# A change to a kernel

A Trainium2 kernel in Tile for eight cores. Each change is traced through the code before it is run; then its result is given, and at the end why.

## The reference

~~~python
import numpy as np
import jax
import jax.numpy as jnp
def _softmax(x, axis=-1):
    return jax.nn.softmax(x, axis=axis)
def _gelu(x):
    return jax.nn.gelu(x, approximate=True)
def _silu(x):
    return jax.nn.silu(x)
def _sigmoid(x):
    return jax.nn.sigmoid(x)
def _layernorm(x, axis=-1, eps=1e-05):
    m = jnp.mean(x, axis=axis, keepdims=True)
    v = jnp.var(x, axis=axis, keepdims=True)
    return (x - m) / jnp.sqrt(v + eps)
def _scatter_add(tgt, idx, src, axis=0):
    return tgt.at[idx].add(src)
def _segment_sum(src, seg, n):
    return jax.ops.segment_sum(src, seg, n)
kernel_name = 'mk_macaron_d1_jaxref_r8_0481f6'
def setup_float32(seed: int=0):
    np.random.seed(seed)
    _w = jnp.asarray
    def _L0_attn_setup():
        import jax, jax.numpy as jnp
        import numpy as np
        key = jax.random.key(0)
        ks = jax.random.split(key, 6)
        B_, S, D, N = (8, 512, 128, 16)
        return {'x': jax.random.normal(ks[0], (B_, S, D), dtype=jnp.float32), 'A': jax.random.normal(ks[1], (N, N), dtype=jnp.float32), 'B': jax.random.normal(ks[2], (D, N), dtype=jnp.float32), 'C': jax.random.normal(ks[3], (N, D), dtype=jnp.float32), 'W_out': jax.random.normal(ks[4], (D, D), dtype=jnp.float32) * 0.02, 'b_out': jax.random.normal(ks[5], (D,), dtype=jnp.float32) * 0.02}
    _L0_attn_in = _L0_attn_setup()
    def _L0_ffn_setup():
        import jax, jax.numpy as jnp
        import numpy as np
        D_IN, D_HID = (128, 512)
        def _ternary(key, shape):
            return jax.random.randint(key, shape, -1, 2).astype(jnp.float32)
        def _tlin(x, w, s):
            return jnp.einsum('bsi,oi->bso', x, w) * s
        key = jax.random.key(0)
        ks = jax.random.split(key, 12)
        inv = lambda fan: 1.0 / np.sqrt(fan).astype(np.float32)
        return {'x': jax.random.normal(ks[0], (4, 256, D_IN), dtype=jnp.float32), 'w1_w': _ternary(ks[1], (D_HID, D_IN)), 'w1_s': jax.random.uniform(ks[2], (D_HID,), dtype=jnp.float32) * inv(D_IN), 'w2_w': _ternary(ks[3], (D_HID, D_IN)), 'w2_s': jax.random.uniform(ks[4], (D_HID,), dtype=jnp.float32) * inv(D_IN), 'h1_w': _ternary(ks[5], (D_HID, D_HID)), 'h1_s': jax.random.uniform(ks[6], (D_HID,), dtype=jnp.float32) * inv(D_HID), 'h2_w': _ternary(ks[7], (D_HID, D_HID)), 'h2_s': jax.random.uniform(ks[8], (D_HID,), dtype=jnp.float32) * inv(D_HID), 'w3_w': _ternary(ks[9], (D_IN, D_HID)), 'w3_s': jax.random.uniform(ks[10], (D_IN,), dtype=jnp.float32) * inv(D_HID)}
    _L0_ffn_in = _L0_ffn_setup()
    _d = {'L0_attn_x': _L0_attn_in['x'], 'L0_attn_A': _L0_attn_in['A'], 'L0_attn_B': _L0_attn_in['B'], 'L0_attn_C': _L0_attn_in['C'], 'L0_attn_W_out': _L0_attn_in['W_out'], 'L0_attn_b_out': _L0_attn_in['b_out'], 'L0_ffn_w1_w': _L0_ffn_in['w1_w'], 'L0_ffn_w1_s': _L0_ffn_in['w1_s'], 'L0_ffn_w2_w': _L0_ffn_in['w2_w'], 'L0_ffn_w2_s': _L0_ffn_in['w2_s'], 'L0_ffn_h1_w': _L0_ffn_in['h1_w'], 'L0_ffn_h1_s': _L0_ffn_in['h1_s'], 'L0_ffn_h2_w': _L0_ffn_in['h2_w'], 'L0_ffn_h2_s': _L0_ffn_in['h2_s'], 'L0_ffn_w3_w': _L0_ffn_in['w3_w'], 'L0_ffn_w3_s': _L0_ffn_in['w3_s']}
    _x0 = _d['L0_attn_x']
    _d['L0_attn_x'] = jax.random.normal(jax.random.fold_in(jax.random.key(0), 1), (8, 512, 128), dtype=_x0.dtype)
    del _x0
    return _d
def reference_float32(L0_attn_x, L0_attn_A, L0_attn_B, L0_attn_C, L0_attn_W_out, L0_attn_b_out, L0_ffn_w1_w, L0_ffn_w1_s, L0_ffn_w2_w, L0_ffn_w2_s, L0_ffn_h1_w, L0_ffn_h1_s, L0_ffn_h2_w, L0_ffn_h2_s, L0_ffn_w3_w, L0_ffn_w3_s):
    def _L0_attn_ref(x, A, B, C, W_out, b_out):
        import jax, jax.numpy as jnp
        import numpy as np
        xB = jnp.einsum('bsd,dn->sbn', x, B)
        h0 = jnp.zeros((x.shape[0], A.shape[0]), dtype=x.dtype)
        def step(h, xb_t):
            h = jnp.tanh(xb_t + h @ A.T)
            return (h, h)
        _, hs = jax.lax.scan(step, h0, xB)
        y = jnp.einsum('sbn,nd->bsd', hs, C)
        return y @ W_out.T + b_out
    def _L0_ffn_ref(x, w1_w, w1_s, w2_w, w2_s, h1_w, h1_s, h2_w, h2_s, w3_w, w3_s):
        import jax, jax.numpy as jnp
        import numpy as np
        D_IN, D_HID = (128, 512)
        def _ternary(key, shape):
            return jax.random.randint(key, shape, -1, 2).astype(jnp.float32)
        def _tlin(x, w, s):
            return jnp.einsum('bsi,oi->bso', x, w) * s
        h = jax.nn.silu(_tlin(x, w1_w, w1_s)) * _tlin(x, w2_w, w2_s)
        h = jax.nn.gelu(_tlin(h, h1_w, h1_s), approximate=False)
        h = jax.nn.gelu(_tlin(h, h2_w, h2_s), approximate=False)
        return _tlin(h, w3_w, w3_s)
    x = L0_attn_x
    x = x + 0.5 * _L0_ffn_ref(_layernorm(x, axis=-1), L0_ffn_w1_w, L0_ffn_w1_s, L0_ffn_w2_w, L0_ffn_w2_s, L0_ffn_h1_w, L0_ffn_h1_s, L0_ffn_h2_w, L0_ffn_h2_s, L0_ffn_w3_w, L0_ffn_w3_s)
    x = x + _L0_attn_ref(_layernorm(x, axis=-1), L0_attn_A, L0_attn_B, L0_attn_C, L0_attn_W_out, L0_attn_b_out)
    x = x + 0.5 * _L0_ffn_ref(_layernorm(x, axis=-1), L0_ffn_w1_w, L0_ffn_w1_s, L0_ffn_w2_w, L0_ffn_w2_s, L0_ffn_h1_w, L0_ffn_h1_s, L0_ffn_h2_w, L0_ffn_h2_s, L0_ffn_w3_w, L0_ffn_w3_s)
    return x
_drawn_inputs = setup_float32
def setup_float32(seed=0):
    import zlib
    import numpy as np
    out = dict(_drawn_inputs(seed))
    spreads = {}
    factors = {}
    for name, (base, spread) in spreads.items():
        noise = np.random.default_rng([zlib.crc32(name.encode()), seed]).standard_normal(out[name].shape)
        drawn = base * np.exp(spread * noise) if base else spread * noise
        out[name] = jnp.asarray(drawn.astype(out[name].dtype))
    for name, factor in factors.items():
        out[name] = (out[name] * factor).astype(out[name].dtype)
    return out
def setup_inputs():
    return {k: jnp.asarray(v).astype(jnp.bfloat16) for k, v in setup_float32(0).items()}
def reference(**inputs):
    out = reference_float32(**{k: v.astype(jnp.float32) for k, v in inputs.items()})
    return jax.tree.map(lambda v: v.astype(jnp.bfloat16), out)
~~~

## The kernel

This version passes the check below.

~~~python
import concourse.bass as bass
from concourse import mybir
F32 = mybir.dt.float32
BF = mybir.dt.bfloat16
ACT = mybir.ActivationFunctionType
ALU = mybir.AluOpType
D = 128
S = 512
N = 16
L = 32
K = S // L
TR = 4
NT = L // TR
TT = K * TR
EPS = 1e-5
BIAS = 32
class Op:
    def __init__(self, eng, dur, fn, deps=(), prio=0.0, rel=0.0, alloc=None, frees=(), scan=False):
        self.eng, self.dur, self.fn, self.deps = eng, dur, fn, [d for d in deps if d is not None]
        self.prio, self.rel, self.alloc, self.frees, self.scan = prio, rel, alloc, frees, scan
        self.start = None
class Bank:
    def __init__(self, cls):
        self.cls, self.idx, self.users = cls, None, 0
WAIT = {"pe": 0.02, "act": 0.10, "dve": 0.12, "pool": 0.10}
LAT = {"pe": 0.20, "act": 0.175, "dve": 0.145, "pool": 0.08}
def place(ops, banks):
    free = {e: 0.0 for e in LAT}
    pools = {c: [(0.0, b) for b in bs] for c, bs in banks.items()}
    for o in ops:
        o.left = sum(1 for d in o.deps if d.start is None)
        o.kids = []
        for bk in o.frees:
            bk.users += 1
    for o in ops:
        for d in o.deps:
            d.kids.append(o)
    ready = [o for o in ops if o.left == 0]
    done = []
    def at(o):
        t = o.rel
        for d in o.deps:
            lat = 0.0 if (d.eng == o.eng == "pe") else LAT[d.eng]
            t = max(t, d.start + d.dur + lat)
        return t
    for o in ready:
        o.at = at(o)
    while ready:
        guard = {}
        for o in ready:
            if o.scan:
                t = max(o.at, free[o.eng])
                guard[o.eng] = min(guard.get(o.eng, 1e9), t)
                if o.eng == "pe":
                    guard["act"] = min(guard.get("act", 1e9), t + o.dur + LAT["pe"])
                else:
                    guard["pe"] = min(guard.get("pe", 1e9), t + o.dur + LAT["act"])
        cand = []
        for o in ready:
            t = max(o.at, free[o.eng])
            if o.alloc is not None:
                p = pools[o.alloc.cls]
                if not p:
                    continue
                t = max(t, min(p)[0])
            g = guard.get(o.eng)
            if not o.scan and g is not None and t < g + 0.064 and t + o.dur > g + 0.005:
                t = g + (0.064 if o.eng == "act" else 0.012)
            cand.append((t, o.prio, o))
        t, _, o = min(cand, key=lambda c: c[:2])
        t, _, o = min((c for c in cand if c[2].eng == o.eng and c[0] <= t + WAIT[o.eng]), key=lambda c: (c[1], c[0]))
        o.start = t
        free[o.eng] = t + o.dur
        if o.alloc is not None:
            p = pools[o.alloc.cls]
            m = min(p)
            p.remove(m)
            o.alloc.idx = m[1]
        for bk in o.frees:
            bk.users -= 1
            bk.end = max(getattr(bk, "end", 0.0), t + o.dur + LAT[o.eng])
            if bk.users == 0:
                pools[bk.cls].append((bk.end, bk.idx))
        ready.remove(o)
        done.append(o)
        for k in o.kids:
            k.left -= 1
            if k.left == 0:
                k.at = at(k)
                ready.append(k)
    assert len(done) == len(ops)
    return sorted(done, key=lambda o: o.start)
def input_shard_spec():
    return {"L0_attn_x": (("core_a", "core_b", "hbm"), None, None)}
def kernel(tc, ins, outs):
    nc = tc.nc
    x = ins["L0_attn_x"]
    out = outs[0]
    with tc.sbuf_pool(name="const", bufs=1) as cp, \
         tc.tile_pool(name="dr", bufs=1, space=bass.MemoryType.DRAM) as dp, \
         tc.psum_pool(name="ps", bufs=1) as pp:
        xs = cp.tile([128, NT // 2, D], BF, name="xs")
        xr = x[0].rearrange("(k m j) d -> k m j d", k=K, m=NT // 2)
        def load_x(m, eng):
            eng.dma_start(out=xs[:, m, :], in_=xr[:, m])
        def nat_tile(name, rows_per):
            w = ins[name]
            return cp.tile([128, rows_per, w.shape[1]], BF, name=name + "_n")
        def load_nat(name, eng, rows_per):
            t = nat_tile(name, rows_per)
            eng.dma_start(out=t[:], in_=ins[name][:, :].rearrange("(p b) i -> p b i", b=rows_per))
            return t
        def load_s(name, eng, b):
            s = ins[name]
            t = cp.tile([128, b], BF, name=name + "_n")
            eng.dma_start(out=t[:], in_=s[:].rearrange("(p b) -> p b", b=b))
            return t
        ones = cp.tile([128, 128], BF, name="ones")
        ident = cp.tile([128, 128], BF, name="ident")
        mhalf = cp.tile([128, 8], F32, name="mhalf")
        warm = cp.tile([128, 1], F32, name="warm")
        wrm = cp.tile([128, 512], BF, name="wrm")
        An = cp.tile([128, 128], BF, name="An")
        Cn = cp.tile([128, D], BF, name="Cn")
        Wo = cp.tile([D, D], BF, name="Wo")
        Cp = cp.tile([128, D], BF, name="Cp")
        BT = cp.tile([128, 128], BF, name="BT")
        hsA = cp.tile([128, NT, 2, K, TR], BF, name="hsA")
        hw = cp.tile([128, NT, K, TR], BF, name="hw")
        st0 = cp.tile([128, K + 1], BF, name="st0")
        st1 = cp.tile([128, K + 1], BF, name="st1")
        xnzA = cp.tile([128, NT, D], BF, name="xnzA")
        xnz = [xnzA[:, g, :] for g in range(NT)]
        hqA = cp.tile([128, 2 * NT, 5, TT], BF, name="hqA")
        ET = mybir.EngineType
        with tc.manual_schedule(engines={ET.DVE, ET.Activation, ET.Pool, ET.SP}):
            nc.vector.memset(wrm[:], 1.0)
            nc.gpsimd.memset(ones[:], 1.0)
            nc.vector.memset(mhalf[:], -0.5)
            load_x(0, nc.sync)
            w1s = load_s("L0_ffn_w1_s", nc.scalar, 4)
            w1n = load_nat("L0_ffn_w1_w", nc.sync, 4)
            w2s = load_s("L0_ffn_w2_s", nc.scalar, 4)
            w2n = load_nat("L0_ffn_w2_w", nc.sync, 4)
            nc.gpsimd.affine_select(out=ident[:], in_=ones[:], pattern=[[-1, 128]], base=0, channel_multiplier=1,
                                    compare_op=ALU.is_equal, fill=0.0)
            load_x(1, nc.scalar)
            h1n = load_nat("L0_ffn_h1_w", nc.sync, 4)
            nc.scalar.activation(warm[:], mhalf[:, 0:1], ACT.Gelu)
            h1s = load_s("L0_ffn_h1_s", nc.gpsimd, 4)
            h2s = load_s("L0_ffn_h2_s", nc.gpsimd, 4)
            w3s = load_s("L0_ffn_w3_s", nc.gpsimd, 1)
            h2n = load_nat("L0_ffn_h2_w", nc.sync, 4)
            load_x(2, nc.sync)
            w3n = load_nat("L0_ffn_w3_w", nc.sync, 1)
            load_x(3, nc.sync)
            for t in [An, BT, Cn, Cp, hw, st0, st1, xnzA]:
                nc.vector.memset(t[:], 0.0)
            hqp = hqA[:].rearrange("p (i h) b t -> p h i b t", h=2)
            for h in range(2):
                nc.vector.memset(hqp[:, h, :, 4 * (1 - h), :], 0.0)
            nc.sync.dma_start(out=BT[:, 0:N], in_=ins["L0_attn_B"][:, :])
            nc.sync.dma_start(out=An[0:N, 0:N], in_=ins["L0_attn_A"][:, :])
            nc.sync.dma_start(out=Cn[0:N, :], in_=ins["L0_attn_C"][:, :])
            nc.sync.dma_start(out=Wo[:], in_=ins["L0_attn_W_out"][:, :])
            nc.sync.dma_start(out=Cp[BIAS:BIAS + 1, :], in_=ins["L0_attn_b_out"][:].rearrange("(o d) -> o d", o=1))
        bank = [pp.tile([128, 512], F32, name=f"bank{i}") for i in range(8)]
        for i in range(9):
            nc.tensor.matmul(bank[7][:], lhsT=wrm[:, 0:128], rhs=wrm[:], start=True, stop=True)
        perm = ident[:].rearrange("p (k h r) -> p h k r", k=K, h=2)
        permc = cp.tile([128, 2, K, TR], BF, name="permc")
        AT = cp.tile([128, 128], BF, name="AT")
        CT = cp.tile([D, 128], BF, name="CT")
        WoT = cp.tile([D, D], BF, name="WoT")
        x1 = cp.tile([128, NT // 2, D], F32, name="x1")
        xnT = cp.tile([D, NT, TT], BF, name="xnT")
        xT1 = cp.tile([D, NT // 2, 2, K, TR], BF, name="xT1")
        xT2 = cp.tile([D, NT, TT], BF, name="xT2")
        x2 = cp.tile([128, NT // 2, D], F32, name="x2")
        WT = {n: cp.tile([128, c, b, 128], BF, name=n + "T")
              for n, c, b in (("w1", 1, 4), ("w2", 1, 4), ("h1", 4, 4), ("h2", 4, 4), ("w3", 4, 1))}
        ops = []
        T0 = 8.8
        def op(eng, dur, fn, deps=(), prio=0.0, rel=0.0, **kw):
            o = Op(eng, dur, fn, deps, prio, max(0.0, rel - T0), **kw)
            ops.append(o)
            return o
        def v(bk, *shape):
            t = bank[bk.idx]
            n = 1
            for d_ in shape:
                n *= d_
            ap = t[:, 0:n]
            if len(shape) == 2:
                return ap.rearrange("p (a b) -> p a b", a=shape[0])
            if len(shape) == 3:
                return ap.rearrange("p (a b c) -> p a b c", a=shape[0], b=shape[1])
            return ap
        MM = 0.033
        idr = 11.3
        def scale(sc, nb, name, rel, prio, extra=1.0):
            scf = cp.tile([128, nb], F32, name=name + "_sf")
            return scf, op("dve", 0.071, lambda: nc.vector.tensor_scalar(scf[:], sc[:], extra, None, ALU.mult),
                           rel=rel, prio=prio)
        def diags(scf, dep, nb, name, eng, prio):
            ds = []
            for b in range(nb):
                d = cp.tile([128, 128], BF, name=f"{name}_d{b}")
                e = nc.vector if eng == "dve" else nc.gpsimd
                ds.append((d, op(eng, 0.163 if eng == "dve" else 0.574,
                                 lambda d=d, b=b: e.tensor_scalar(d[:], ident[:], scf[:, b:b + 1], None, ALU.mult),
                                 [dep], prio, idr)))
            return ds
        def prep(n, nat, ds, cs, cls, act, rel, prio):
            t = WT[n]
            nin, nb = t.shape[1], t.shape[2]
            bk = Bank(cls)
            mm = []
            for i, c in enumerate(cs):
                for b in range(nb):
                    src = nat[:, b, :].rearrange("p (q c) -> p c q", c=nin)[:, c, :]
                    mm.append(op("pe", 0.066,
                                 lambda i=i, b=b, src=src: nc.tensor.matmul(v(bk, len(cs), nb, 128)[:, i, b, :], lhsT=src,
                                                                            rhs=ds[b][0][:], start=True, stop=True),
                                 [ds[b][1]] + mm[-1:], prio, rel, alloc=None if mm else bk))
            dst = t[:, cs[0]:cs[-1] + 1]
            if act:
                return op("act", 0.478, lambda: nc.scalar.copy(out=dst, in_=v(bk, len(cs), nb, 128)), mm, prio, frees=[bk])
            return op("dve", 0.598, lambda: nc.vector.tensor_copy(out=dst, in_=v(bk, len(cs), nb, 128)), mm, prio,
                      frees=[bk])
        ohs = op("pool", 1.0, lambda: nc.gpsimd.tensor_copy(
            out=hsA[:].rearrange("p g h k r -> p (g h k r)"), in_=ident[:, BIAS:BIAS + 1].to_broadcast([128, NT * 2 * TT])),
            [], 70, idr)
        def stats(src, sl, deps, prio, name, rel=0.0):
            st = cp.tile([128, 6], F32, name="st_" + name)
            mv = cp.tile([128, 2], F32, name="mv_" + name)
            rs = cp.tile([128, 1], F32, name="rs_" + name)
            o = op("dve", 0.2, lambda: nc.vector.bn_stats(out=st[sl, :], in_=src()), deps, prio, rel)
            o = op("dve", 0.075, lambda: nc.vector.bn_aggr(out=mv[sl, :], in_=st[sl, :]), [o], prio)
            o = op("dve", 0.069, lambda: nc.vector.tensor_scalar(mv[sl, 1:2], mv[sl, 1:2], EPS, None, ALU.add), [o], prio)
            o = op("pool", 0.505, lambda: nc.gpsimd.tensor_tensor(rs[sl, :], mv[sl, 1:2], mhalf[sl, 0:1], ALU.pow), [o],
                   prio)
            return mv, rs, o
        def ln_pair(m, prio, rel):
            mv, rs, o = stats(lambda: xs[:, m, :], slice(0, 128), [], prio, f"p{m}", rel)
            xn = cp.tile([128, D], BF, name=f"xnp{m}")
            bk = Bank("zt")
            o = op("dve", 0.223, lambda: nc.vector.tensor_scalar(xn[:], xs[:, m, :], mv[:, 0:1], rs[:], ALU.subtract,
                                                                 ALU.mult), [o], prio)
            o = op("pe", 0.066, lambda: nc.tensor.matmul(v(bk, 2, K, TR), lhsT=xn[:], rhs=perm, start=True, stop=True),
                   [o], prio, idr, alloc=bk)
            return op("act", 0.158, lambda: nc.scalar.copy(out=xT1[:, m], in_=v(bk, 2, K, TR)), [o], prio, frees=[bk])
        def rows(gs):
            return slice((gs[0] % 2) * TT, (gs[-1] % 2) * TT + TT)
        def lnT(src, gs, dst, deps, prio, name, frees=(), psum=True):
            sl, n = rows(gs), len(gs)
            xn = xnz[gs[0]] if n == 1 else cp.tile([128, D], BF, name="xn_" + name)
            mv, rs, o = stats(src, sl, deps, prio, name)
            bk = Bank("zt")
            no = op("dve", 0.319 if psum else 0.256,
                    lambda: nc.vector.tensor_scalar(xn[sl, :], src(), mv[sl, 0:1], rs[sl, :], ALU.subtract, ALU.mult),
                    [o], prio, frees=frees)
            o = op("pe", n * MM, lambda: nc.tensor.matmul(v(bk, n * TT), lhsT=xn[:, :], rhs=ident[:, sl], start=True,
                                                          stop=True), [no], prio, alloc=bk)
            o = op("act", 0.05 + n * 0.054, lambda: nc.scalar.copy(out=dst, in_=v(bk, n * TT)), [o], prio, frees=[bk])
            return no, o
        def hidden(wname, wdeps, h, hdeps, dst, n, prio):
            bk = Bank("h")
            mm = []
            for b in range(4):
                for c in range(4):
                    mm.append(op("pe", n * MM, lambda b=b, c=c: nc.tensor.matmul(
                        v(bk, 4, n * TT)[:, b, :], lhsT=WT[wname][:, c, b, :], rhs=h[:, c, :], start=(c == 0),
                        stop=(c == 3)), hdeps + [wdeps[c]] + mm[-1:], prio, alloc=None if mm else bk))
            res = []
            for q in range(n):
                w = 4 // n
                res.append(op("act", 0.264, lambda q=q, w=w: nc.scalar.activation(
                    dst[:, q * w:q * w + w, :], v(bk, 4, n * TT)[:, q * w:q * w + w, :], ACT.Gelu),
                    mm, prio, frees=[bk]))
            return res
        def ffn(gs, i, xT, xdep, pr, res=None):
            n = len(gs)
            w = n * TT
            prio = pr[0]
            if n == 1:
                ab = [Bank("ab")] * 2
                va = lambda: v(ab[0], 2, 4, w)[:, 0]
                vb = lambda: v(ab[0], 2, 4, w)[:, 1]
            else:
                ab = [Bank("ab"), Bank("ab")]
                va = lambda: v(ab[0], 4, w)
                vb = lambda: v(ab[1], 4, w)
            mms = []
            for j, vv in ((0, va), (1, vb)):
                mm = []
                for b in range(4):
                    first = not mm and (j == 0 or n == 2)
                    mm.append(op("pe", n * MM, lambda j=j, b=b, vv=vv: nc.tensor.matmul(
                        vv()[:, b, :], lhsT=WT["w1" if j == 0 else "w2"][:, 0, b, :], rhs=xT, start=True, stop=True),
                        [xdep, (wd1, wd2)[j]] + (mm[-1:] or (mms[0][-1:] if mms else [])), prio,
                        alloc=ab[j] if first else None))
                mms.append(mm)
            th = cp.tile([128, 4, w], F32, name=f"th{i}")
            u = cp.tile([128, 4, w], F32, name=f"u{i}")
            h = cp.tile([128, 4, w], BF, name=f"h{i}")
            hg = cp.tile([128, 4, w], BF, name=f"hg{i}")
            k = 4 // n
            ths = [op("act", 0.264, lambda q=q: nc.scalar.activation(
                th[:, q * k:q * k + k, :], va()[:, q * k:q * k + k, :], ACT.Tanh, scale=0.5),
                mms[0] + (mms[1] if n == 1 else []), prio) for q in range(n)]
            o = op("dve", 0.068 + 0.267 * n, lambda: nc.vector.scalar_tensor_tensor(u[:], th[:], 1.0, va(), ALU.add, ALU.mult),
                   ths, prio, frees=[ab[0]])
            o = op("dve", 0.068 + 0.267 * n, lambda: nc.vector.tensor_tensor(h[:], u[:], vb(), ALU.mult), [o] + mms[1], prio,
                   frees=[ab[1]])
            prio = pr[1]
            o = hidden("h1", wdh1, h, [o], hg[:], n, prio)
            prio = pr[2]
            if n == 1:
                t = hqA[:, gs[0] + (0 if res is not None else NT)]
                hp = gs[0] % 2
                dst = t[:, hp:hp + 4, :]
                lhs = lambda c: t[:, c:c + 2, :].rearrange("p a b -> p (a b)")
            else:
                hq = cp.tile([128, 4, w], BF, name=f"hq{i}")
                dst = hq[:]
                lhs = lambda c: hq[:, c, :]
            o = hidden("h2", wdh2, hg, o, dst, n, prio)
            prio = pr[3]
            z = Bank("zt")
            last = None
            if res is not None:
                last = op("pe", 0.066, lambda: nc.tensor.matmul(v(z, D), lhsT=permc[:].rearrange("p h k r -> p (h k r)"),
                                                                rhs=xs[:, res, :], start=True, stop=False),
                          o + [operm], prio, alloc=z)
            for c in range(4):
                last = op("pe", 0.066, lambda c=c: nc.tensor.matmul(
                    v(z, D), lhsT=lhs(c), rhs=WT["w3"][:, c, 0, :],
                    start=(c == 0 and res is None), stop=(c == 3)),
                    o + [wd3] + ([last] if last else []), prio, alloc=None if last else z)
            return z, last
        c1, o1 = scale(w1s, 4, "w1", 12.0, 1)
        c2, o2 = scale(w2s, 4, "w2", 12.2, 2, 0.5)
        wd1 = prep("w1", w1n, diags(c1, o1, 4, "w1", "dve", 2), [0], "ab", True, 12.0, 2)
        lnp = {0: ln_pair(0, 4, 11.2)}
        wd2 = prep("w2", w2n, diags(c2, o2, 4, "w2", "dve", 5), [0], "ab", True, 12.6, 5)
        operm = op("dve", 0.102, lambda: nc.vector.tensor_copy(out=permc[:], in_=perm), [], 60, idr)
        ch1, oh1 = scale(h1s, 4, "h1", 13.2, 10)
        dh1 = diags(ch1, oh1, 4, "h1", "dve", 11)
        ch2, oh2 = scale(h2s, 4, "h2", 13.6, 10)
        dh2 = diags(ch2, oh2, 4, "h2", "pool", 12)
        wdh1 = [prep("h1", h1n, dh1, [c], "h", c % 2 == 0, 14.9, 20) for c in range(4)]
        wdh2 = [prep("h2", h2n, dh2, [c], "zt", c % 2 == 0, 16.5, 30) for c in range(4)]
        cw3, ow3 = scale(w3s, 1, "w3", 15.0, 31, 0.5)
        dw3 = diags(cw3, ow3, 1, "w3", "dve", 32)
        wd3 = prep("w3", w3n, dw3, range(4), "zt", True, 17.0, 40)
        groups1 = [(1,), (2, 3), (4, 5), (6, 7), (0,)]
        groups2 = [(0, 1), (2, 3), (4, 5), (6,), (7,)]
        for m in range(1, NT // 2):
            lnp[m] = ln_pair(m, 70 + 10 * m, (0, 13.2, 16.7, 17.4)[m])
        bA = Bank("zt")
        oA = op("pe", 0.066, lambda: nc.tensor.matmul(v(bA, 128), lhsT=An[:], rhs=ident[:], start=True, stop=True), [], 90,
                17.6, alloc=bA)
        oA = op("dve", 0.198, lambda: nc.vector.tensor_copy(out=AT[:], in_=v(bA, 128)), [oA], 90, frees=[bA])
        nt_done, x1_done = {}, {}
        for gi, gs in enumerate(groups1):
            m = gs[0] // 2
            sl = rows(gs)
            h0 = gs[0] % 2
            p1 = 100 + 10 * gi
            z, o = ffn(gs, gi, xT1[:, m, h0:h0 + len(gs)].rearrange("d h k r -> d (h k r)"), lnp[m],
                       (15, 25, 35, 45) if gi == 0 else [p1] * 4, m)
            dst = xnT[:, gs[0]:gs[0] + len(gs), :].rearrange("d g t -> d (g t)")
            if gi == 0:
                n, o = lnT(lambda z=z, sl=sl: v(z, D)[sl, :], gs, dst, [o], 46, f"a{gi}", [z])
                x1o = op("act", 0.158, lambda z=z, sl=sl, m=m: nc.scalar.copy(out=x1[sl, m, :], in_=v(z, D)[sl, :]),
                         [n], 120, frees=[z])
            else:
                x1o = op("act", 0.158, lambda z=z, sl=sl, m=m: nc.scalar.copy(out=x1[sl, m, :], in_=v(z, D)[sl, :]),
                         [o], p1, frees=[z])
                n, o = lnT(lambda sl=sl, m=m: x1[sl, m, :], gs, dst, [x1o], p1, f"a{gi}", psum=False)
            for g in gs:
                nt_done[g], x1_done[g] = o, x1o
        bC, bW, bP = Bank("zt"), Bank("zt"), Bank("zt")
        oC = op("pe", 0.066, lambda: nc.tensor.matmul(v(bC, 128), lhsT=Cn[:], rhs=ident[:], start=True, stop=True), [], 190,
                18.0, alloc=bC)
        oC = op("dve", 0.198, lambda: nc.vector.tensor_copy(out=CT[:], in_=v(bC, 128)), [oC], 190, frees=[bC])
        oW = op("pe", 0.066, lambda: nc.tensor.matmul(v(bW, 128), lhsT=Wo[:], rhs=ident[:], start=True, stop=True), [], 190,
                18.4, alloc=bW)
        oW = op("dve", 0.198, lambda: nc.vector.tensor_copy(out=WoT[:], in_=v(bW, 128)), [oW], 190, frees=[bW])
        oP = op("pe", 0.066, lambda: nc.tensor.matmul(v(bP, 128), lhsT=CT[:], rhs=WoT[:], start=True, stop=True), [oC, oW],
                190, 18.6, alloc=bP)
        oP = op("dve", 0.198, lambda: nc.vector.tensor_copy(out=Cp[0:N, :], in_=v(bP, 128)[0:N, :]), [oP], 190, frees=[bP])
        def sbank(q):
            return bank[6 + q % 2][:, 0:TT].rearrange("p (k r) -> p k r", k=K)
        seq = [(0, g) for g in range(1, NT)] + [(1, g) for g in range(NT)]
        prev, pdep = st0[:, 0:K], oA
        ends, hs_done = [], {}
        for q, (final, g) in enumerate(seq):
            if q == NT - 1:
                prev = st1[:, 0:K]
            ox = op("pe", MM, lambda q=q, g=g: nc.tensor.matmul(
                sbank(q), lhsT=BT[:], rhs=xnT[:, g, :], start=True, stop=False, skip_group_check=True),
                [nt_done[g]] + ([ends[q - 2]] if q >= 2 else []), 1 + 0.01 * q, 17.4)
            for r in range(TR):
                pdep = op("pe", 0.008, lambda q=q, r=r, prev=prev: nc.tensor.matmul(
                    sbank(q)[:, :, r], lhsT=AT[:], rhs=prev, start=False, stop=True, skip_group_check=True),
                    [ox, pdep, ohs], 0, scan=True)
                gi = [i_ for i_, gs in enumerate(groups2) if g in gs][0]
                buf = hsA[:, gi, g % 2, :, r] if final else hw[:, g, :, r]
                dst = st1[0:N, 1:K + 1] if q == NT - 2 and r == TR - 1 else buf[0:N]
                pdep = op("act", 0.064, lambda q=q, r=r, dst=dst: nc.scalar.activation(
                    dst, sbank(q)[0:N, :, r], ACT.Tanh), [pdep], 0, scan=True)
                prev = buf
            ends.append(pdep)
            hs_done[g] = pdep
        NG = len(groups2)
        ybufs = [dp.tile([8, len(gs), TT, D], BF, name=f"ybuf{i}") for i, gs in enumerate(groups2)]
        ys = [cp.tile([128, D], BF, name=f"y{i}") for i in range(NG)]
        ov = out[:, :, :].rearrange("b (k c q) d -> c (b k) (q d)", k=K, c=NT)
        with tc.collective(replica_groups=[list(range(8))], shared_outs=[yb[:] for yb in ybufs], sems=NG) as cc:
            def send(i, gs):
                yv = ybufs[i][:].rearrange("s h t d -> s (h t) d")
                inc = cc.remote_dma_broadcast_einops(yv, ys[i][rows(gs), :], remote_sem=cc.sems[i], repeat="R p d -> S R p d")
                cc.wait_inc(cc.sems[i], inc, acquire=[ybufs[i][:]])
                for j, g in enumerate(gs):
                    nc.sync.dma_start(out=ov[g], in_=ybufs[i][:, j].rearrange("b (k q) d -> b k (q d)", q=TR))
            for i, gs in enumerate(groups2):
                m = gs[0] // 2
                sl = rows(gs)
                pr = 300 + 10 * i
                ba = Bank("zt")
                o = op("pe", 0.066, lambda i=i, ba=ba: nc.tensor.matmul(
                    v(ba, D), lhsT=hsA[:, i].rearrange("p h k r -> p (h k r)"), rhs=Cp[:], start=True, stop=True),
                    [hs_done[gs[-1]], oP], pr, 19.0, alloc=ba)
                ox2 = op("dve", 0.202, lambda ba=ba, sl=sl, m=m: nc.vector.tensor_tensor(
                    x2[sl, m, :], v(ba, D)[sl, :], x1[sl, m, :], ALU.add), [o] + [x1_done[g] for g in gs], pr, frees=[ba])
                dst = xT2[:, gs[0]:gs[0] + len(gs), :].rearrange("d g t -> d (g t)")
                n, o = lnT(lambda m=m, sl=sl: x2[sl, m, :], gs, dst, [ox2] + [nt_done[g] for g in gs], pr, f"b{i}", psum=False)
                z, o = ffn(gs, 8 + i, dst, o, [pr] * 4)
                o = op("dve", 0.202, lambda i=i, m=m, z=z, sl=sl: nc.vector.tensor_tensor(
                    ys[i][sl, :], v(z, D)[sl, :], x2[sl, m, :], ALU.add), [o], pr, frees=[z])
                op("pool", 0.1, lambda i=i, gs=gs: send(i, gs), [o], pr)
            with tc.manual_schedule(engines={ET.DVE, ET.PE, ET.Activation, ET.Pool}):
                for o in place(ops, {"ab": [0, 1], "h": [2, 3], "zt": [4, 5]}):
                    o.fn()
~~~

## The check

Each version is built for the chip and then run in the instruction-level simulator with its race detector on. The run must end, and the outputs must be finite and agree with the reference within bounds. A version can fail by a data race, a semaphore race, a deadlock, NaN or inf, wrong values, a read of memory that it has not written, or a refusal by the build. The simulator fills memory that was never written with NaN and refuses most reads of bytes that still belong to an earlier tile. Tile gives a tile its slot at its first write; tiles of one tag take their slots in the order in which the code first writes them, while other ready work may be reordered; a deadlock over slots is found when the kernel is built.

## Change 1, to the kernel above

~~~diff
--- before.py
+++ after.py
@@ -24,7 +24,7 @@
         self.cls, self.idx, self.users = cls, None, 0
 WAIT = {"pe": 0.02, "act": 0.10, "dve": 0.12, "pool": 0.10}
 LAT = {"pe": 0.20, "act": 0.175, "dve": 0.145, "pool": 0.08}
-def place(ops, banks):
+def place(ops, banks, fill=None, fill_from=0.0):
     free = {e: 0.0 for e in LAT}
     pools = {c: [(0.0, b) for b in bs] for c, bs in banks.items()}
     for o in ops:
@@ -89,6 +89,14 @@
                 k.at = at(k)
                 ready.append(k)
     assert len(done) == len(ops)
+    pe = sorted((o for o in done if o.eng == "pe"), key=lambda o: o.start)
+    for a, b in zip(pe, pe[1:]):
+        t = a.start + a.dur
+        while fill is not None and a.start > fill_from and b.start - t > 0.30:
+            o = Op("pe", 0.38, fill)
+            o.start = t + 0.001
+            done.append(o)
+            t += 0.40
     return sorted(done, key=lambda o: o.start)
 def input_shard_spec():
     return {"L0_attn_x": (("core_a", "core_b", "hbm"), None, None)}
@@ -353,11 +361,11 @@
         wdh2 = [prep("h2", h2n, dh2, [c], "zt", c % 2 == 0, 16.5, 30) for c in range(4)]
         cw3, ow3 = scale(w3s, 1, "w3", 15.0, 31, 0.5)
         dw3 = diags(cw3, ow3, 1, "w3", "dve", 32)
-        wd3 = prep("w3", w3n, dw3, range(4), "zt", True, 17.0, 40)
-        groups1 = [(1,), (2, 3), (4, 5), (6, 7), (0,)]
-        groups2 = [(0, 1), (2, 3), (4, 5), (6,), (7,)]
+        wd3 = prep("w3", w3n, dw3, range(4), "zt", True, 17.0, 34)
+        groups1 = [(1,), (2,), (3,), (4, 5), (6, 7), (0,)]
+        groups2 = [(0,), (1,), (2, 3), (4, 5), (6,), (7,)]
         for m in range(1, NT // 2):
-            lnp[m] = ln_pair(m, 70 + 10 * m, (0, 13.2, 16.7, 17.4)[m])
+            lnp[m] = ln_pair(m, (0, 16, 50, 51)[m], (0, 13.2, 16.7, 17.4)[m])
         bA = Bank("zt")
         oA = op("pe", 0.066, lambda: nc.tensor.matmul(v(bA, 128), lhsT=An[:], rhs=ident[:], start=True, stop=True), [], 90,
                 17.6, alloc=bA)
@@ -367,9 +375,9 @@
             m = gs[0] // 2
             sl = rows(gs)
             h0 = gs[0] % 2
-            p1 = 100 + 10 * gi
+            p1 = 49 if gi == 1 else 100 + 10 * gi
             z, o = ffn(gs, gi, xT1[:, m, h0:h0 + len(gs)].rearrange("d h k r -> d (h k r)"), lnp[m],
-                       (15, 25, 35, 45) if gi == 0 else [p1] * 4, m)
+                       ((15, 25, 35, 45), (22, 33, 48, 49))[gi] if gi < 2 else [p1] * 4, m)
             dst = xnT[:, gs[0]:gs[0] + len(gs), :].rearrange("d g t -> d (g t)")
             if gi == 0:
                 n, o = lnT(lambda z=z, sl=sl: v(z, D)[sl, :], gs, dst, [o], 46, f"a{gi}", [z])
@@ -392,7 +400,7 @@
                 190, 18.6, alloc=bP)
         oP = op("dve", 0.198, lambda: nc.vector.tensor_copy(out=Cp[0:N, :], in_=v(bP, 128)[0:N, :]), [oP], 190, frees=[bP])
         def sbank(q):
-            return bank[6 + q % 2][:, 0:TT].rearrange("p (k r) -> p k r", k=K)
+            return bank[6][:, (q % 8) * TT:(q % 8 + 1) * TT].rearrange("p (k r) -> p k r", k=K)
         seq = [(0, g) for g in range(1, NT)] + [(1, g) for g in range(NT)]
         prev, pdep = st0[:, 0:K], oA
         ends, hs_done = [], {}
@@ -441,6 +449,8 @@
                 o = op("dve", 0.202, lambda i=i, m=m, z=z, sl=sl: nc.vector.tensor_tensor(
                     ys[i][sl, :], v(z, D)[sl, :], x2[sl, m, :], ALU.add), [o], pr, frees=[z])
                 op("pool", 0.1, lambda i=i, gs=gs: send(i, gs), [o], pr)
+            def fill():
+                nc.tensor.matmul(bank[7][:, 0:448], lhsT=wrm[:, 0:128], rhs=wrm[:, 0:448], start=True, stop=True)
             with tc.manual_schedule(engines={ET.DVE, ET.PE, ET.Activation, ET.Pool}):
-                for o in place(ops, {"ab": [0, 1], "h": [2, 3], "zt": [4, 5]}):
+                for o in place(ops, {"ab": [0, 1], "h": [2, 3], "zt": [4, 5]}, fill, 5.0):
                     o.fn()
~~~

### Trace

1. Hunks in order.
 - `place` gains `fill` and `fill_from`.
 - After placement, extra PE ops are inserted into PE gaps longer than 0.30.
 - `wd3` gets priority 34. `groups1` grows from 5 to 6 groups and `groups2` from 5 to 6. `lnp` priorities change.
 - `p1` and the `pr` tuple change for group 1.
 - `sbank(q)` moves from `bank[6 + q % 2]`, columns 0:64, to `bank[6]`, columns `(q % 8) * 64` onwards.
 - `fill()` writes `bank[7][:, 0:448]` from `wrm`, and `place` is called with `fill, 5.0`.

2. Fill ops.
 - The loop pairs neighbouring PE ops and adds `Op("pe", 0.38, fill)` at `t + 0.001`. It then raises `t` by 0.40 while more than 0.30 remains, so a fill may overrun `b.start` on the model clock.
 - Only order matters to the code: `sorted(done, key=lambda o: o.start)`. With b.start - t = 0.31, the fill starts at t + 0.001, before b. With a gap of 0.75, the second starts at t + 0.401, still before b. No true op changes its relative position.
 - Operands: `wrm` is [128, 512] BF, filled by `nc.vector.memset(wrm[:], 1.0)`, and the moving width 448 is inside one bank. K = 128 on both sides.
 - Is `bank[7]` read by anyone? The pools hand out 0 to 5 and the new `sbank` uses only 6. Only the warm-up matmuls also write 7, on the same engine. Bank 7 is clear of conflicts.

3. Six groups through the shapes.
 - `groups1`: `(1,),(2,),(3,)` go through the n == 1 path, then two pairs, then `(0,)`. `ffn` names use i = 0..5 and 8..13, so no names repeat.
 - `ab`: one bank as (2,4,64) = 512 fp32, exactly one bank. Two `frees` entries give users = 2, matched by the u and h ops.
 - `hqA` index: `gs[0]` in the first pass (1, 2, 3, 0) and `gs[0] + NT` in the second (8, 9, 14, 15). All are below 16, and parity is kept, so the zeroed block `4 * (1 - h)` is the one not written by `hp:hp+4`. For g = 2, blocks 0..3 are written and block 4 is zero; `c = 3` reads 3 and 4. All bytes are written.

4. Does `xnz` reuse break? Groups 0 and 1 are now single in both passes, so `xnz[0]` and `xnz[1]` are written twice. The second write's deps contain `[nt_done[g] for g in gs]`, which follows the first pass's PE read and its ACT copy. `rows(gs)` depends on g alone, so the same half is rewritten and the other half keeps its memset zeros. That write-after-read is ordered.

5. `hsA` and the sends.
 - `gi` runs 0..5 and `hsA` has 8 slots. For `(1,)`, `hsA[:, 1, 1]` is written on rows 0:16; the unused half keeps the `ohs` broadcast of `ident` column 32. `x2` reads only `sl`, so the junk rows are never consumed.
 - `ybufs`, `ys` and `sems=NG` all follow `len(groups2)` = 6. Each send owns one semaphore index and waits its own `inc`.

6. Could the placer starve on banks? `min(cand...)` would fail on an empty list.
 - A z in "zt" waits for `wd3`, which also wants "zt". `wd3` has priority 34, ahead of the z matmuls at 45 and 49, and z needs the whole of hidden h2 first.
 - The "h" pool has h1 preps at priority 20, ahead of hidden at 25 and 33.
 - No full hand placement is made here, so a small possibility of starvation stays, with nothing pointing to it.

7. The scan bank, written out.
 - Base: q = 8 in bank 6, q = 9 in bank 7. New: q = 8 at bank 6 columns 0:64, q = 9 at 64:128, q = 14 at 384:448, q = 7 at 448:512. Width fits; q and q + 8 share a slot, and `ends[q - 2]` keeps them apart.
 - Writers per q: `matmul(sbank(q), lhsT=BT, rhs=xnT, start=True, stop=False)`, then four `matmul(sbank(q)[:, :, r], lhsT=AT, rhs=prev, start=False, ...)`. The four add the recurrent term onto the input term.

8. Question: is the start=True for q + 1 able to land while q still has r steps to add?
 - The dep list of the input matmul is `[nt_done[g]] + [ends[q - 2]]`. For q = 9 that is `nt_done[2]` and `ends[7]`. `ends[7]` is also what releases r = 0 of q = 8. Nothing ties q = 9's input matmul to `ends[8]`.
 - In the placer, r = 0 of q = 8 has priority 0 and goes first. The input matmul of q = 9 has priority 1.09, lasts 0.033, and beats all other non-scan PE work. The next scan op is the tanh, about 0.20 after the matmul, and the next PE scan op follows it by 0.064 + 0.175. The gap easily takes 0.033.
 - So the emitted PE order is: q=8 r=0, q=9 input (start=True), q=8 r=1, r=2, r=3.

9. Effect on the bits. The Trainium skill's PSUM page states that a first matmul clears the written bits of the whole 2 KiB bank over the quadrants it writes, whichever columns it names, and that a later matmul without the flag overwrites where the bit is clear.
 - Output of the q = 9 input is 128 partitions, so all four quadrants of bank 6 are cleared, columns 0:64 of q = 8 included.
 - q = 8 r = 1 then has start=False onto columns whose bit is clear: `AT`·h replaces the input term instead of adding to it. Same for r = 2 and r = 3, each column set being addressed once.
 - The tanh receives A·h alone for three of four time steps. The data are finite, so no NaN.
 - `skip_group_check=True` is on both matmuls, so the group check is asked to stay silent.

10. Other trips.
 - First: q = 0 (g = 1) with q = 1 (g = 2). The input for q = 1 needs only `nt_done[2]`; whether that comes before q = 0 ends depends on the ffn timing, so the loss there is possible rather than certain.
 - Middle: q = 8..13 each have all `nt_done` long complete, since q = 7 needed group `(0,)`, the last. Each next input lands inside the current scan.
 - Last: q = 14 has no successor and keeps its sums, but starts from a wrong state.

11. PE writing bank 6 while ACT reads another slot of it: both are accesses to the one tile `bank[6]`, and Tile orders same-bank pairs of two engines inside a tensor. That costs time and gives no race; PE and ACT follow program order, so no cycle appears either.

12. Size of the error. x·B has spread about 11 (128 terms of unit size), while A·h is about 4. Dropping x·B flips many tanh signs. y scales with 16 values times C times 0.02 weights over 128, near 0.9, beside outputs near 1. Bounds for bf16 cannot absorb that.

13. Weighing: the bit clearing in bank 6 is met on the emitted schedule for most of the final pass, is finite, and raises no error by itself. Placer starvation is only a remote possibility. The forecast is wrong values from the lost input term.

Verdict before the run: it gives wrong values (chance of passing: 5 in 100).

### Result

The version gave wrong values.

~~~text
AssertionError: relative error 7.253361e-01 > 2e-2
assert 0.7253360574219402 < 0.02
~~~

## Trying a fix

Steps 8 and 9 found it: relative error 7.253361e-01 against 2e-2 fits the cleared bits of bank 6 and the lost input term. One repair is to place each input matmul after the previous block's last step; `ends[q - 1]` does so and keeps the single scan bank.

~~~diff
--- before.py
+++ after.py
@@ -410,5 +410,5 @@
             ox = op("pe", MM, lambda q=q, g=g: nc.tensor.matmul(
                 sbank(q), lhsT=BT[:], rhs=xnT[:, g, :], start=True, stop=False, skip_group_check=True),
-                [nt_done[g]] + ([ends[q - 2]] if q >= 2 else []), 1 + 0.01 * q, 17.4)
+                [nt_done[g]] + ([ends[q - 1]] if q >= 1 else []), 1 + 0.01 * q, 17.4)
             for r in range(TR):
                 pdep = op("pe", 0.008, lambda q=q, r=r, prev=prev: nc.tensor.matmul(
~~~

With `ends[q - 1]`, all four recurrent matmuls of a block precede the next `start=True`. That clear then finds no unfinished sum in bank 6, and the input matmul sets the bits of its own columns again. Bank 7 stays for `fill`. The dependency points backwards in `seq`, so it adds no cycle. The new placement could expose a bank starvation or a second wrong value that the large error hid; neither is indicated by the code. Chance of passing: 92 in 100.

The patched version passed the check.

The pass bears out the cause and the single-bank repair; the patched version was not run on a chip. The patch cures the fault with more order than needed: `ends[q - 1]` is block q - 1's last Tanh, though its last recurrent matmul would be enough to protect the sums. Given up is the lead of the input matmul over the previous block's end. Bank 6 for the scan and bank 7 for `fill` are kept.

## Why change 1 failed

The deciding rule is the one on the Trainium skill's PSUM page that step 9 applies: a `start=True` matmul clears written bits by bank and quadrant, not by column. Before the change, `bank[6 + q % 2]` protected these lines: the clear fell in the other bank, whose block had ended at `ends[q - 2]`. By that page a chip loses the term too, without an error (not run).

The trace in hindsight. The forecast was right, and by the real cause. Steps 8 and 9 decided it: step 8 took the emitted order from the dep list and the priorities, and step 9 applied the bank-wide clear.

Step 10 left q = 7 out of its middle trips, though q = 8's input can land inside it, and left q = 0 open. The result does not say which blocks were hit. Step 6's starvation doubt is settled: the failing version was built and ran to a comparison, and the patched version passed with its new placement. Step 12 rested on estimated magnitudes; the error bears out only that the bound is far exceeded. No second fault showed once the order was mended.

To carry over. When accumulating blocks are moved into column slices of one PSUM bank, list every `start=True` matmul that can be emitted between another block's own `start=True` matmul and its last `start=False` matmul, since on trn2 it clears the written bits of the whole bank in the quadrants it writes.
